# Transformer decoder layer with self-attention, cross-attention and expert feed-forward

A Trainium2 kernel in raw Bass, and a series of changes to it. Each change is traced through the code, then its result is given.

Self-attention runs in a loop of `STEPS` iterations, each with four units (two heads times two batches) of eight key tiles, 32 tiles in all. For each tile the tensor engine's `scores` fills one of three two-bank slots of `ps`. One tile in four is exponentiated straight into `ring` by the scalar engine and multiplied by `eslab` on the pool engine, while the other three are added to `slab` by the vector engine and then exponentiated in place. `weighted` accumulates each unit in bank 6 or 7, `heads` and `turn` copy and transpose the sums, and `finish` divides by the denominators and keeps the largest reciprocal in `low`, which decides whether the fallback path runs. The engines are ordered by running counts on semaphores such as `qk_done`, `add_done`, `fexp_done`, `factor_done`, `pv_done`, `turned` and `finished`, and warm-up matmuls supply the first `turned` and `pv_done` increments.

## The inputs

The reference program's inputs, by name, type and shape:

~~~text
x: float32 [2, 1024, 256]
ctx_768: float32 [2, 64, 192]
L0_attn_Wqkv: float32 [768, 256]
L0_attn_Wout: float32 [256, 256]
L0_attn_Wpos: float32 [16, 4]
L0_attn_coeffs: float32 [4, 101]
L0_xattn_w_q: float32 [256, 1024]
L0_xattn_w_k: float32 [192, 1024]
L0_xattn_w_v: float32 [192, 1024]
L0_xattn_w_out: float32 [1024, 256]
L0_xattn_b_out: float32 [256]
L0_ffn_w_gate_w: float32 [256, 8]
L0_ffn_w_gate_b: float32 [8]
L0_ffn_W1: float32 [8, 256, 64]
L0_ffn_b1: float32 [8, 64]
L0_ffn_W2: float32 [8, 64, 256]
L0_ffn_b2: float32 [8, 256]
~~~

## The kernel

This version passes the check below. Parts that the changes do not touch are left out, as marked.

~~~python
from contextlib import ExitStack
import concourse.bass as bass
from concourse import mybir
F32 = mybir.dt.float32
BF16 = mybir.dt.bfloat16
U32 = mybir.dt.uint32
I32 = mybir.dt.int32
ALU = mybir.AluOpType
ACT = mybir.ActivationFunctionType
AX = mybir.AxisListType
P = 128
B, S, D = 2, 1024, 256
TPB = S // P
NT = B * TPB
TOK = B * S
CC = D // P
H, DH = 16, 16
SCALE = DH ** -0.5
RES, TAPS, NF = 128, 101, 4
LINE = 2 * S
SLAB = S + (TPB - 1) * P
XH, XD = 16, 64
KV, DC = 64, 192
XSCALE = XD ** -0.5
HKV = XH * KV
NK = XH * XD // P
E, SUB = 8, 64
NM = E * SUB // P
TOPK, KSEL = 2, S // 2
LN_EPS, DEN_EPS = 1e-5, 1e-6
SHIFT_ROW = 6 * DH
STACK = SHIFT_ROW + 1
AHEAD = 5
UNITS = 4
STEPS = H // 2
TILES = UNITS * TPB
FACTOR_TILES = 2
ESLAB = S + (FACTOR_TILES - 1) * P
ASLAB = SLAB - FACTOR_TILES * P
LOW_SUM = 2.0 ** -80
HALF = TPB // 2
FPOS = 1
BANKS = 8
XBUF = 5
FIN_AT, TURN_AT = 3, 5
UMARGIN = 1.05
Q_ROWS = {1: [(0, 1, 1), (4, 2, 1)], 2: [(1, 2, 2)], 3: [(2, 1, 1)]}
K_ROWS = {1: [(0, 3, 1)], 2: [(3, 2, 1)], 3: [(5, 1, 1)]}
class Counter:
    def __init__(self, eng, sem):
        self.eng, self.sem, self.n = eng, sem, 0
    def __call__(self, ins):
        self.n += 1
        ins.then_inc(self.sem, 1)
        self.eng.wait_ge(self.sem, self.n)
def decoder_layer(nc, x, ctx_in, w_qkv, w_o, w_pos, coeffs, xw_q, xw_k, xw_v, xw_o, xb_o,
                  gate_w, gate_b, ffn_w1, ffn_b1, ffn_w2, ffn_b2, out):
    with ExitStack() as stack:
        def sb(name, shape, dt=F32):
            return stack.enter_context(nc.sbuf_tensor(name, shape, dt))
        def sem(name):
            return stack.enter_context(nc.semaphore(name))
        ps = stack.enter_context(nc.psum_tensor("ps", [P, BANKS, 512], F32))
# ... lines 64 to 70 left out
        hid = big[:, :].rearrange("p (m t) -> p m t", m=NM)
        ring = sb("ring", [P, TPB, S])
        side = sb("side", [P, 7936])
        v_st = sb("v_st", [P, UNITS, TPB, 32])
# ... lines 75 to 78 left out
        xvw = sb("xvw", [P, B, NK, D])
        ident = sb("ident", [P, P])
        anti = sb("anti", [P, P])
        ones = sb("ones", [P, P])
        bo_bc = sb("bo_bc", [P, D])
        st = sb("st", [P, 4, 6])
# ... lines 85 to 168 left out
        d_q = nc.dram_tensor("d_q", (7, H * DH, TOK), BF16, kind="Internal").ap()
        d_k = nc.dram_tensor("d_k", (7, H * DH, TOK), BF16, kind="Internal").ap()
        d_line = nc.dram_tensor("d_line", (H, LINE), F32, kind="Internal").ap()
        d_max = nc.dram_tensor("d_max", (2, S), BF16, kind="Internal").ap()
        d_eline = nc.dram_tensor("d_eline", (H, LINE), F32, kind="Internal").ap()
# ... lines 174 to 183 left out
        EXP_LINE = 8
        PARTS_OUT = sum(2 * len(runs) for rows in (Q_ROWS, K_ROWS) for runs in rows.values())
# ... lines 186 to 201 left out
        def turns(name, g):
            return [(name, (g, c), "act") for c in range(CC)]
# ... lines 204 to 217 left out
        TURN_LAG, OUT_LAG = 3, 4
# ... lines 219 to 233 left out
        for kind, k in plan:
            if kind == "wo":
                jobs += turns("oT", k) + [("wo", 2 * k + i, "dve") for i in range(2)]
            elif kind in ("norm2T", "norm3T"):
                jobs += turns(kind, k)
            elif kind == "logits":
                jobs += [("xl", (k, hf), "dve") for hf in range(2)]
            elif kind == "probs":
                jobs += [("xpT", (k, hf), "act") for hf in range(2)]
            elif kind == "out":
                jobs += [("xo", k, "dve")]
        jobs += [("gate", 0, "act"), ("gateT", 0, "dve")]
# ... lines 246 to 258 left out
        took = {"act": act_took, "dve": dve_took}
        def taken(eng, j):
            who = jobs[j][2]
            eng.wait_ge(took[who], sum(k[2] == who for k in jobs[:j + 1]))
        def bank(j):
            return ps[:, j % BANKS, :]
        def job(pe, name, key):
            j = index[name, key]
            if j >= BANKS:
                taken(pe, j - BANKS)
            return bank(j)
        def result(eng, name, key):
            j = index[name, key]
            eng.wait_ge(job_done, j + 1)
            return bank(j)
        def after(eng, name, key):
            eng.wait_ge(job_done, index[name, key] + 1)
        lnr_at = [(g // 2) * S + 512 * (1 - g % 2) for g in range(4)]
        slot_of = [g % 3 for g in range(TILES)]
        pv_pos = [h + k for h in range(0, TILES, HALF) for k in (0, 2, 3, FPOS)]
        rank = {g: i for i, g in enumerate(pv_pos)}
        FACTORS, ADDS = TILES // HALF, TILES - TILES // HALF
        key_tile = [(2, 0, 3, 4, 5, 1, 6, 7)[g % TPB] for g in range(TILES)]
        def is_factor(g):
            return g % HALF == FPOS
        def factors_to(g):
            return (g + HALF - FPOS) // HALF
        def slot_before(g):
            k = g - 1
            while slot_of[k % TILES] != slot_of[g % TILES]:
                k -= 1
            return k
        def read_out(eng, it, g):
            if is_factor(g):
                eng.wait_ge(fexp_done, it * FACTORS + factors_to(g))
            else:
                eng.wait_ge(add_done, it * ADDS + (g + 1 - factors_to(g)))
        def ring_free(eng, it, g):
            eng.wait_ge(pv_done, it * TILES + rank[g] + 1)
        block = stack.enter_context(nc.Block())
        @block.sync
        def _(sp):
            sp.dma_start(w_nat, w_qkv.rearrange("(a p) c -> p a c", p=P)).then_inc(w_in, 16)
            sp.dma_start(wo_nat, w_o.rearrange("(a p) c -> p a c", p=P)).then_inc(w_in, 16)
            for g in range(4):
                sp.dma_start(xt[:, 4 * g:4 * g + 4, :],
                             x.rearrange("b (t p) c -> p (b t) c", p=P)[:, 4 * g:4 * g + 4, :]).then_inc(x_in[g], 16)
            for w_sb, w in ((wk_nat, xw_k), (wv_nat, xw_v)):
                sp.dma_start(w_sb[:, 0, :], w[0:P, :]).then_inc(xw_in, 16)
# ... lines 308 to 316 left out
            for half, rows, dst in ((1, K_ROWS, d_k), (0, Q_ROWS, d_q)):
                sp.wait_ge(part3_done, 8 * (2 - half))
                for e in range(2):
                    for part, runs in rows.items():
                        for first, n, step in runs:
                            to = dst[first:first + step * (n - 1) + 1:step, e * P:(e + 1) * P, :].rearrange("r q t -> q r t")
                            frm = parts[half][:, e, part - 1, :].unsqueeze(1).broadcast_to([P, n, TOK])
                            sp.dma_start(to, frm).then_inc(parts_out, 16)
# ... lines 325 to 329 left out
            def load_products(head, u, b, done):
                for dst, src in ((st_q, d_q), (st_k, d_k)):
                    v = bass.AP(tensor=src.tensor, offset=head * (DH * TOK) + b * S,
                                ap=[[H * DH * TOK, 6], [TOK, DH], [1, S]])
                    sp.dma_start(dst[0:SHIFT_ROW, u, :], v).then_inc(done, 16)
            def load_stack(head, u):
                load_products(head, u, u % 2, stack_in[u])
                v = bass.AP(tensor=d_q.tensor, offset=6 * H * DH * TOK + head * (DH * TOK) + (u % 2) * S,
                            ap=[[TOK, 1], [1, S]])
                sp.dma_start(st_q[SHIFT_ROW:STACK, u, :], v).then_inc(stack_in[u], 16)
            def load_slab(dst, src, head, at, n, done):
                v = bass.AP(tensor=src.tensor, offset=head * LINE + at, ap=[[1, P], [1, n]])
                sp.dma_start(dst, v).then_inc(done, 16)
            for u in range(UNITS):
                load_stack(u // 2, u)
                if u % 2 == 0:
                    load_slab(slab[:, u // 2, :], d_line, u // 2, FACTOR_TILES * P, ASLAB, slab_in[u // 2])
                    load_slab(eslab[:, u // 2, :], d_eline, u // 2, 0, ESLAB, eslab_in[u // 2])
            with sp.Fori(0, STEPS - 1) as it:
                for u in range(UNITS):
                    sp.wait_ge(qk_done, it * TILES + TPB * (u + 1))
                    load_stack(it * 2 + 2 + u // 2, u)
                    if u % 2 == 1:
                        sp.wait_ge(add_done, it * ADDS + ADDS // UNITS * (u + 1))
                        load_slab(slab[:, u // 2, :], d_line, it * 2 + 2 + u // 2, FACTOR_TILES * P, ASLAB, slab_in[u // 2])
                        sp.wait_ge(factor_done, it * FACTORS + FACTORS // UNITS * (u + 1))
                        sp.sem_inc(load_go, 1)
                        load_slab(eslab[:, u // 2, :], d_eline, it * 2 + 2 + u // 2, 0, ESLAB, eslab_in[u // 2])
            sp.wait_ge(general_known, 1)
            with sp.If(sp.value_load(general[0:1, 0:1], min_val=0, max_val=1) > 0):
                with sp.Fori(0, H) as h:
                    for b in range(B):
                        n = h * B + (b + 1)
                        sp.wait_ge(g_fin, n)
                        load_products(h, 0, b, g_in)
                        load_slab(slab_g, d_line, h, 0, SLAB, g_in)
                        sp.wait_ge(g_max, n)
                        with nc.allow_non_contiguous_dma("a column of maxima to a row"):
                            sp.dma_start(d_max.rearrange("a (t p) -> p a t", p=P), mx_p[:, :, :]).then_inc(g_maxout, 16)
# ... lines 369 to 384 left out
        def _(pool):
            step = Counter(pool, pool_step)
            for m in (ident, anti):
                step(pool.memset(m[:, :], 0.0))
            step(pool.affine_select(out=ident[:, :], in_=ident[:, :], compare_op=ALU.not_equal, fill=1.0,
                                    base=0, pattern=[[-1, P]], channel_multiplier=1))
            pool.sem_inc(const_ready, 1)
            step(pool.affine_select(out=anti[:, :], in_=anti[:, :], compare_op=ALU.not_equal, fill=1.0,
                                    base=1 - P, pattern=[[1, P]], channel_multiplier=1))
            pool.sem_inc(const_ready, 1)
            step(pool.iota(ramp, pattern=[[1, RES]], base=0, channel_multiplier=-1, allow_small_or_imprecise_dtypes=True))
            step(pool.tensor_scalar(ramp, ramp, 0.0, None, ALU.max))
            step(pool.tensor_scalar(ramp, ramp, 1.0 / (RES - 1), None, ALU.mult))
            step(pool.memset(biasT, 0.0))
            step(pool.memset(onehot, 1.0))
            for at, base, way in ((0, (RES - 1) * (S - 1), -1), (S, RES - 1, 1)):
# ... lines 401 to 403 left out
                step(pool.affine_select(out=part, in_=part, compare_op=ALU.is_ge, fill=0.0, base=(S - 1) // 2 - base,
                                        pattern=[[-way * (RES - 1), S]], channel_multiplier=S - 1))
            pool.sem_inc(const_ready, 1)
            step(pool.memset(kbd, 0.0))
            step(pool.memset(vbd, 0.0))
            pool.sem_inc(const_ready, 1)
            step(pool.memset(norm_sel, 1.0))
            for e in range(2):
                part = norm_sel[:, e, :]
                step(pool.affine_select(out=part, in_=part, compare_op=ALU.is_ge, fill=0.0, base=P * e,
                                        pattern=[[-DH, 32]], channel_multiplier=1))
                step(pool.affine_select(out=part, in_=part, compare_op=ALU.is_ge, fill=0.0, base=DH - 1 - P * e,
                                        pattern=[[DH, 32]], channel_multiplier=-1))
            step(pool.memset(gw_sb[:, :, :], 0.0))
            step(pool.memset(ones[:, :], 1.0))
            pool.sem_inc(const_ready, 1)
            after(pool, "xa", 7)
            after(pool, "vT", 1)
            step(pool.memset(v_all[:, :, :, DH:32], 0.0))
            pool.memset(v_all[:, :, :, DH:DH + 1], 1.0).then_inc(v_zeroed, 1)
            for i, (half, n, e) in enumerate(proj_order):
                taken(pool, index["proj", (half, n, e)])
                pool.wait_ge(part2_done, i + 1)
                p_ = parts[half][:, e, :, n * 512:(n + 1) * 512]
                pool.tensor_tensor(p_[:, 2, :], resid[:, i % 4, :], p_[:, 1, :], ALU.subtract).then_inc(part3_done, 1)
            pool.wait_ge(v_zeroed, 1)
            after(pool, "norm", 7)
            pool.wait_ge(parts_out, 16 * PARTS_OUT)
            step(pool.memset(st_k[SHIFT_ROW:STACK, :, :], -1.0))
            pool.sem_inc(const_ready, 1)
            def stage(head, u):
                b = u % 2
                return pool.tensor_copy(v_st[:, u, :, :], v_all[:, b * TPB:(b + 1) * TPB, :, :].rearrange(
                    "p t h d -> p t (h d)")[:, :, bass.ds(head * 32, 32)])
            taken(pool, index["v", NT // 2 - 1])
            for u in range(UNITS - 1):
                stage(u // 2, u).then_inc(v_staged, 1)
            def attention(it, last=False):
                for k in range(FACTORS):
                    g, u = k * HALF + FPOS, k * HALF // TPB
                    if k % 4 == 0:
                        pool.wait_ge(eslab_in[u // 2], it * 16 + 16)
                    pool.wait_ge(fexp_done, it * FACTORS + (k + 1))
                    r_ = ring[:, g % TPB, :]
                    jt = key_tile[g]
                    pool.tensor_tensor(r_, r_, eslab[:, u // 2, jt * P:jt * P + S], ALU.mult).then_inc(factor_done, 1)
                    if k % 2 == 0 and (u == 0 or not last):
                        pool.wait_ge(pv_done, it * TILES + TPB * (u + 1))
                        pool.sem_inc(stage_go, 1)
                        stage(it * 2 + (1 if u == 0 else 2 + (u - 1) // 2), (u - 1) % UNITS).then_inc(v_staged, 1)
            with pool.Fori(0, STEPS - 1) as it:
                attention(it)
            attention(STEPS - 1, last=True)
            pool.wait_ge(general_known, 1)
            with pool.If(pool.value_load(general[0:1, 0:1], min_val=0, max_val=1) > 0):
                pool.memset(st_k[SHIFT_ROW:SHIFT_ROW + 2, 0, :], -1.0).then_inc(g_rows, 1)
                with pool.Fori(0, H) as h:
                    for b in range(B):
                        pool.wait_ge(g_fin, h * B + (b + 1))
                        pool.sem_inc(stage_go, 1)
                        pool.tensor_copy(v_st[:, 0, :, :], v_all[:, b * TPB:(b + 1) * TPB, :, :].rearrange(
                            "p t h d -> p t (h d)")[:, :, bass.ds(h * 32, 32)]).then_inc(g_v, 1)
# ... lines 466 to 479 left out
            step(pool.affine_select(out=blk, in_=blk, compare_op=ALU.is_ge, fill=0.0, base=7,
                                    pattern=[[8, 16], [0, 8]], channel_multiplier=-1))
            step(pool.iota(expw, pattern=[[-1, E]], base=E, channel_multiplier=0, allow_small_or_imprecise_dtypes=True))
            step(pool.iota(r_s[:, 12:13].bitcast(I32), pattern=[[0, 1]], base=0, channel_multiplier=1))
            pool.sem_inc(ffn_const, 1)
            for kind, k in plan:
                if kind == "norm2":
# ... lines 487 to 495 left out
        def _(act):
# ... lines 497 to 503 left out
            def copy(name, key, dst, **kw):
                act.activation(dst, result(act, name, key), ACT.Copy, **kw).then_inc(act_took, 1)
            def turned_group(name, g):
                for c in range(CC):
                    copy(name, (g, c), lnT[:, c, g * 512:(g + 1) * 512])
# ... lines 509 to 518 left out
            for n in range(2):
                b_ = result(act, "kT", n)
                for hl in range(2):
                    rows = slice(64 * hl, 64 * hl + 64)
                    for b in range(B):
                        ins = act.activation(kbd[rows, b * NK + 4 * n:b * NK + 4 * n + 4, 64 * hl:64 * hl + 64],
                                             b_[rows, :].rearrange("p (k c) -> p k c", k=4)[:, :, b * KV:(b + 1) * KV],
                                             ACT.Copy)
                        ins.then_inc(act_took if hl and b else act_step, 1)
            turned_group("lnT", 2)
            taken(act, index["line", 0])
            act.activation(eline_sb, line_sb, ACT.Exp).then_inc(act_step, 1)
            wqT_f = wqT.rearrange("p a b -> p (a b)")
            for n in range(4):
# ... lines 533 to 540 left out
            def second_part(i):
                half, n, e = proj_order[i]
                taken(act, index["proj", (half, n, e)])
                act.activation(parts[half][:, e, 1, n * 512:(n + 1) * 512], resid[:, i % 4, :], ACT.Copy).then_inc(part2_done, 1)
            def bound(n):
                b_ = result(act, "norm", 4 + n)
                if n == 0:
                    act.wait_ge(kmax_done, 1)
                act.activation(bound_sb[:, n * 512:(n + 1) * 512], b_[0:H, :], ACT.Sqrt,
                               scale=head_s[:, 4 + n // 2:5 + n // 2]).then_inc(act_took, 1)
            for i, (half, n, e) in enumerate(proj_order):
                act.activation(parts[half][:, e, 0, n * 512:(n + 1) * 512], result(act, "proj", (half, n, e)), ACT.Copy,
                               scale=SCALE if half == 0 else 1.0).then_inc(part1_done, 1)
                if i:
                    second_part(i - 1)
                if e == 1 and i // 2 - 1 >= 4:
                    bound(i // 2 - 5)
            second_part(15)
            bound(3)
            act.wait_ge(v_zeroed, 1)
            for n in range(NT // 2):
                act.activation(v_all[:, 2 * n:2 * n + 2, :, 0:DH],
                               result(act, "v", n).rearrange("p (t h d) -> p t h d", t=2, h=H),
                               ACT.Copy).then_inc(act_took, 1)
            def heads(o):
                return act.activation(o_sb[:, o, :], ps[:, 6 + o, 0:D], ACT.Copy).then_inc(heads_out, 1)
            with act.Fori(0, STEPS) as it:
                for k in range(FACTORS):
                    g = k * HALF
                    act.wait_ge(qk_done, it * TILES + g + FPOS + 1)
                    ring_free(act, it, g + FPOS)
                    slot = slot_of[g + FPOS]
                    act.activation(ring[:, (g + FPOS) % TPB, :],
                                   ps[:, 2 * slot:2 * slot + 2, :].rearrange("p a b -> p (a b)"), ACT.Exp).then_inc(fexp_done, 1)
                    for first in (g, g + 2, g + 3):
                        act.wait_ge(add_done, it * ADDS + (first + 1 - factors_to(first)))
                        r_ = ring[:, first % TPB, :]
                        act.activation(r_, r_, ACT.Exp).then_inc(exp_done, 1)
                    if k % 2 == 0:
                        u = g // TPB
                        act.wait_ge(pv_done, it * TILES + TPB * (u + 1))
                        heads((u - 1) % 2)
            act.wait_ge(pv_done, (STEPS * UNITS + 1) * TPB)
            heads(1)
            act.wait_ge(general_known, 1)
            with act.If(act.value_load(general[0:1, 0:1], min_val=0, max_val=1) > 0):
                with act.Fori(0, H) as h:
                    for b in range(B):
                        for jt in range(TPB):
                            act.wait_ge(g_add, h * (B * 2 * TPB) + (b * 2 * TPB + TPB + jt + 1))
                            r_ = ring[:, jt % 2, :]
                            act.activation(r_, r_, ACT.Exp).then_inc(g_exp, 1)
                        act.wait_ge(g_pv, h * B + (b + 1))
                        act.activation(o_sb[:, 0, :], ps[:, 6, 0:D], ACT.Copy).then_inc(g_heads, 1)
            for kind, k in plan:
                if kind == "wo":
                    turned_group("oT", k)
                elif kind in ("norm2T", "norm3T"):
                    turned_group(kind, k)
                elif kind == "logits":
                    act.wait_ge(centred, 2 * k + 2)
                    v = xp[:, k % XBUF, :]
                    act.activation(v, v, ACT.Exp, scale=XSCALE).then_inc(xexp_done, 1)
                elif kind == "probs":
                    for hf in range(2):
                        copy("xpT", (k, hf), xpT[:, k % 3, hf * 512:(hf + 1) * 512])
            copy("gate", 0, gT)
            act.wait_ge(gcentred, 1)
            act.activation(gates[:, 1, :], gates[:, 0, :], ACT.Exp).then_inc(gexp_done, 1)
            for m, n in w1_order:
                act.activation(hid[:, m, n * 512:(n + 1) * 512], result(act, "w1", (m, n)), ACT.Gelu,
                               bias=b1_sb[:, m:m + 1]).then_inc(act_took, 1)
        @block.tensor
        def _(pe):
            def end(ins):
                ins.then_inc(job_done, 1)
            def turn4(name, key, ins_):
                b_ = job(pe, name, key)
                for src, m, at in ins_:
                    last = pe.transpose(b_[0:src.shape[1], at:at + P], src, m[:, :])
                end(last)
            def turn_norm(name, kind, g, m, back=False):
                i_ = ln_order.index((kind, g))
                pe.wait_ge(ln_done, i_ + 1)
                for c in range(CC):
                    turn4(name, (g, c), [(xn[:, i_ % 2, i, c * P:(c + 1) * P], m, (3 - i if back else i) * P)
                                         for i in range(4)])
            def cross_weights(w, name, n):
                b_ = job(pe, name, n)
                for i in range(4):
                    k = 4 * n + i
                    pe.matmul(b_[:, i * P:(i + 1) * P], w[:, 0, k * P:(k + 1) * P], ctxT[:, 0, :],
                              start=True, stop=False, skip_group_check=True)
                    last = pe.matmul(b_[:, i * P:(i + 1) * P], w[0:DC - P, 1, k * P:(k + 1) * P], ctxT[0:DC - P, 1, :],
                                     start=False, stop=True, skip_group_check=True)
                end(last)
            def cross_keys(n):
                c, b, k0 = n // 4, n // 2 % 2, 4 * (n % 2)
                b_ = job(pe, "xa", n)
                for i in range(4):
                    last = pe.matmul(b_[:, i * P:(i + 1) * P], wqT[:, k0 + i, c * P:(c + 1) * P], kbd[:, b * NK + k0 + i, :],
                                     start=True, stop=True, skip_group_check=True)
                end(last)
# ... lines 644 to 695 left out
            def norm(k):
                pe.wait_ge(sq_done, 2 * k + 2)
                b_ = job(pe, "norm", k)
                for e in range(2):
                    last = pe.matmul(b_[0:32, :], norm_sel[:, e, :], sq[:, (2 * k + e) % 4, :],
                                     start=(e == 0), stop=(e == 1))
                end(last)
            for i, (half, n, e) in enumerate(proj_order):
                b_ = job(pe, "proj", (half, n, e))
                src = lnTr if half else lnT
                for c in range(CC):
                    last = pe.matmul(b_, wT[:, c, half * D + e * P:half * D + (e + 1) * P],
# ... lines 708 to 712 left out
            for n in range(NT // 2):
                b_ = job(pe, "v", n)
                for i in range(2):
                    for c in range(CC):
                        last = pe.matmul(b_[:, i * D:(i + 1) * D], lnTr[:, c, (2 * n + i) * P:(2 * n + i + 1) * P],
                                         wT[:, c, 2 * D:3 * D], start=(c == 0), stop=(c == CC - 1), skip_group_check=True)
                end(last)
            def scores(it, g):
                gi = g % TILES
                u, jt = gi // TPB, key_tile[gi]
                if gi % TPB == 0:
                    pe.wait_ge(stack_in[u], it * 48 + 48 * (1 + g // TILES))
                if slot_before(g) >= 0:
                    read_out(pe, it, slot_before(g))
                for q in range(2):
                    last = pe.matmul(ps[:, 2 * slot_of[gi] + q, :], st_k[0:STACK, u, jt * P:(jt + 1) * P],
                                     st_q[0:STACK, u, q * 512:(q + 1) * 512], start=True, stop=True)
                last.then_inc(qk_done, 1)
            def weighted(it, i):
                g = pv_pos[i]
                u, o = i // TPB, i // TPB % 2
                if i % TPB == 0:
                    pe.wait_ge(v_staged, it * UNITS + u + 1)
                    pe.wait_ge(finished, it * UNITS + u + 1)
                if is_factor(g):
                    pe.wait_ge(factor_done, it * FACTORS + g // HALF + 1)
                else:
                    pe.wait_ge(exp_done, it * ADDS + (g + 1 - factors_to(g)))
                for c in range(4):
                    last = pe.matmul(ps[32 * c:32 * c + 32, 6 + o, 0:D], v_st[:, u, key_tile[g], :],
                                     ring[:, g % TPB, c * D:(c + 1) * D],
                                     start=(i % TPB == 0), stop=(i % TPB == TPB - 1), skip_group_check=True)
                last.then_inc(pv_done, 1)
            def turn(wait, o):
                pe.wait_ge(heads_out, wait)
                for t in range(2):
                    last = pe.transpose(ps[:, 6 + o, D + t * P:D + (t + 1) * P], o_sb[:, o, t * P:(t + 1) * P], ident[:, :])
                last.then_inc(turned, 1)
            def attention(it, last=False):
                for i in range(TILES):
                    if i + AHEAD < TILES or not last:
                        scores(it, i + AHEAD)
                    weighted(it, i)
                    if i % TPB == TURN_AT:
                        turn(it * UNITS + (i // TPB + 1), (i // TPB + 1) % 2)
            taken(pe, index["v", NT // 2 - 1])
            pe.wait_ge(const_ready, 6)
            for i in range(2):
                for t in range(2):
                    at = (1 - i) * D + t * P
                    last = pe.matmul(ps[:, 6 + i, at:at + P], ones[:, :], ones[:, :], start=True, stop=True,
                                     skip_group_check=True)
                last.then_inc(*((turned, 1), (pv_done, TPB))[i])
            for g in range(AHEAD):
                scores(0, g)
            with pe.Fori(0, STEPS - 1) as it:
                attention(it)
            attention(STEPS - 1, last=True)
            turn(STEPS * UNITS + 1, 1)
            pe.wait_ge(worst_done, 1)
            pe.transpose(ps[0:1, 0, 0:P], worst[:, 0:1], ident[:, :]).then_inc(worst_turned, 1)
            pe.wait_ge(general_known, 1)
            with pe.If(pe.value_load(general[0:1, 0:1], min_val=0, max_val=1) > 0):
                pe.wait_ge(g_rows, 1)
                with pe.Fori(0, H) as h:
                    for b in range(B):
# ... lines 779 to 781 left out
                        for qt in range(TPB):
                            if qt >= 2:
                                pe.wait_ge(g_add, base + (qt - 1))
                            for q in range(2):
                                last = pe.matmul(ps[:, 2 * (qt % 2) + q, :], st_q[0:SHIFT_ROW, 0, qt * P:(qt + 1) * P],
                                                 st_k[0:SHIFT_ROW, 0, q * 512:(q + 1) * 512], start=True, stop=True)
                            last.then_inc(g_qk, 1)
                        pe.wait_ge(g_row, n * 16)
                        pe.wait_ge(g_v, n)
                        for jt in range(TPB):
                            pe.wait_ge(g_add, base + (TPB + jt - 1))
                            for q in range(2):
                                last = pe.matmul(ps[:, 2 * (jt % 2) + q, :], st_k[0:SHIFT_ROW + 2, 0, jt * P:(jt + 1) * P],
                                                 st_q[0:SHIFT_ROW + 2, 0, q * 512:(q + 1) * 512], start=True, stop=True)
                            last.then_inc(g_qk, 1)
                            pe.wait_ge(g_exp, h * (B * TPB) + (b * TPB + jt + 1))
                            for c in range(4):
                                last = pe.matmul(ps[32 * c:32 * c + 32, 6, 0:D], v_st[:, 0, jt, :],
                                                 ring[:, jt % 2, c * D:(c + 1) * D],
                                                 start=(jt == 0), stop=(jt == TPB - 1), skip_group_check=True)
                        last.then_inc(g_pv, 1)
                        pe.wait_ge(g_heads, n)
                        for t in range(2):
                            last = pe.transpose(ps[:, 6, D + t * P:D + (t + 1) * P], o_sb[:, 0, t * P:(t + 1) * P], ident[:, :])
                        last.then_inc(g_turned, 1)
                pe.wait_ge(g_fin, H * B + 1)
# ... lines 808 to 851 left out
            def hidden(key):
                m, n = key
                b_ = job(pe, "w1", key)
                for c in range(CC):
                    last = pe.matmul(b_, w1[:, c, m * P:(m + 1) * P], lnT[:, c, n * 512:(n + 1) * 512],
                                     start=(c == 0), stop=(c == CC - 1))
                end(last)
            def second(t):
                b_ = job(pe, "w2", t)
                for m in range(NM):
                    pe.matmul(b_[:, 0:D], hid[:, m, t * P:(t + 1) * P], w2[:, m, :], start=(m == 0), stop=False)
                end(pe.matmul(b_[:, 0:D], sel_f[:, (t % TPB) * P:(t % TPB + 1) * P], b2x[:, t // TPB, :],
                              start=False, stop=True))
# ... lines 865 to 890 left out
        def _(dve):
# ... lines 892 to 919 left out
            def first_norm(g):
                dve.wait_ge(x_in[g], 16)
                layer_norm("norm1", g)
            def take_back(g):
                for c in range(CC):
                    dve.tensor_copy(lnTr[:, c, lnr_at[g]:lnr_at[g] + 512], result(dve, "lnTr", (g, c))).then_inc(dve_took, 1)
# ... lines 926 to 952 left out
            for i, (half, n, e) in enumerate(proj_order):
# ... lines 954 to 957 left out
                dve.scalar_tensor_tensor(out=resid[:, i % 4, :], in0=bank(index["proj", (half, n, e)]),
                                         scalar=SCALE if half == 0 else 1.0, in1=p1, op0=ALU.mult,
                                         op1=ALU.subtract).then_inc(dve_took, 1)
                if i >= 4:
# ... lines 962 to 970 left out
            def finish(col, n, b):
                heads = ps[:, 6 + b, D:2 * D].rearrange("p (t c d) -> p t c d", t=2, c=4)
                dve.wait_ge(turned, n + 1)
                dve.reciprocal(rs[:, :, :], heads[:, :, :, DH]).then_inc(attn_step, 1)
                dve.wait_ge(attn_step, n * 2 + 1)
                dve.tensor_tensor(low[:, :, :], low[:, :, :], rs[:, :, :], ALU.max).then_inc(attn_step, 1)
                dst = o_all[:, b * TPB:(b + 1) * TPB, :].rearrange("p (c t) k -> p t c k", t=2)[:, :, :, bass.ds(col, DH)]
                dve.tensor_tensor(dst, heads[:, :, :, 0:DH], rs[:, :, :].unsqueeze(3).broadcast_to([P, 2, 4, DH]),
                                  ALU.mult).then_inc(finished, 1)
                dve.wait_ge(attn_step, n * 2 + 2)
            step(dve.memset(low[:, :, :], 0.0))
            with dve.Fori(0, STEPS) as it:
                for g in range(TILES):
                    if is_factor(g):
                        continue
                    u, jt = g // TPB, key_tile[g]
                    if g % (2 * TPB) == 0:
                        dve.wait_ge(slab_in[u // 2], it * 16 + 16)
                    dve.wait_ge(qk_done, it * TILES + g + 1)
                    ring_free(dve, it, g)
                    at = (jt - FACTOR_TILES) * P
                    dve.tensor_tensor(ring[:, g % TPB, :],
                                      ps[:, 2 * slot_of[g]:2 * slot_of[g] + 2, :].rearrange("p a b -> p (a b)"),
                                      slab[:, u // 2, at:at + S], ALU.add).then_inc(add_done, 1)
                    if g % TPB == FIN_AT:
                        finish((it * 2 + u // 2) * DH, it * UNITS + u, u % 2)
            for b in range(B):
                dve.wait_ge(finished, STEPS * UNITS + b)
                finish(H * DH, STEPS * UNITS + b, b)
            dve.wait_ge(finished, STEPS * UNITS + B)
            step(dve.tensor_reduce(worst[:, 0:1], low[:, :, :].rearrange("p a b -> p (a b)"), AX.X, ALU.max))
            dve.sem_inc(worst_done, 1)
            dve.wait_ge(worst_turned, 1)
            step(dve.tensor_reduce(worst[0:1, 1:2], ps[0:1, 0, 0:P], AX.X, ALU.max))
            dve.tensor_scalar(general[:, :], worst[0:1, 1:2], 1.0 / LOW_SUM, None, ALU.is_gt).then_inc(general_known, 1)
            dve.wait_ge(general_known, 1)
            with dve.If(dve.value_load(general[0:1, 0:1], min_val=0, max_val=1) > 0):
                dve.sem_inc(g_fin, 1)
                with dve.Fori(0, H) as h:
                    for b in range(B):
# ... lines 1011 to 1013 left out
                        for qt in range(TPB):
                            dve.wait_ge(g_qk, base + (qt + 1))
                            if qt:
                                dve.wait_ge(g_step, s0 + qt)
                            dve.tensor_tensor(ring[:, qt % 2, :],
                                              ps[:, 2 * (qt % 2):2 * (qt % 2) + 2, :].rearrange("p a b -> p (a b)"),
                                              slab_g[:, qt * P:qt * P + S], ALU.add).then_inc(g_add, 1)
                            dve.wait_ge(g_add, base + (qt + 1))
                            dve.tensor_reduce(mx[:, qt:qt + 1], ring[:, qt % 2, :], AX.X, ALU.max).then_inc(g_step, 1)
                        dve.wait_ge(g_step, s0 + TPB)
                        dve.tensor_copy(mx_p[:, 0, :], mx[:, :]).then_inc(g_step, 1)
# ... lines 1025 to 1028 left out
                        for jt in range(TPB):
                            dve.wait_ge(g_qk, base + (TPB + jt + 1))
                            dve.tensor_tensor(ring[:, jt % 2, :],
                                              ps[:, 2 * (jt % 2):2 * (jt % 2) + 2, :].rearrange("p a b -> p (a b)"),
                                              slab_g[:, jt * P:jt * P + S], ALU.add).then_inc(g_add, 1)
                        heads = ps[:, 6, D:2 * D].rearrange("p (t c d) -> p t c d", t=2, c=4)
                        dve.wait_ge(g_turned, n)
                        dve.reciprocal(rs[:, :, :], heads[:, :, :, DH]).then_inc(g_step, 1)
# ... lines 1037 to 1043 left out
            def sums(t):
                dve.wait_ge(xexp_done, t + 1)
                step(dve.tensor_reduce(x_s[:, 1, t % 8, :], xp[:, t % XBUF, :].rearrange("p (h k) -> p h k", k=KV),
                                       AX.X, ALU.add))
                dve.reciprocal(x_s[:, 1, t % 8, :], x_s[:, 1, t % 8, :]).then_inc(xrecip_done, 1)
            def finish_tile(t):
                if t >= 4:
                    dve.wait_ge(stored[t % 4], 16 * (t // 4))
                dve.tensor_tensor(o_out[:, t % 4, 0:D], result(dve, "w2", t)[:, 0:D], xt[:, t, :], ALU.add).then_inc(out_done, 1)
                dve.wait_ge(out_done, t + 1)
                dve.sem_inc(dve_took, 1)
# ... lines 1055 to 1089 left out
            def wide(v):
                return v.unsqueeze(2).broadcast_to([P, NT, E])
# ... lines 1092 to 1157 left out
_INS = ["x", "ctx_768", "L0_attn_Wqkv", "L0_attn_Wout", "L0_attn_Wpos", "L0_attn_coeffs", "L0_xattn_w_q",
        "L0_xattn_w_k", "L0_xattn_w_v", "L0_xattn_w_out", "L0_xattn_b_out", "L0_ffn_w_gate_w", "L0_ffn_w_gate_b",
        "L0_ffn_W1", "L0_ffn_b1", "L0_ffn_W2", "L0_ffn_b2"]
_OUTS = [((B, S, D), "float32")]
def kernel(**inputs):
# ... lines 1163 to 1168 left out
    for name in _INS:
        a = _np.ascontiguousarray(inputs[name])
        arrays[f"in_{name}_dram"] = a
        args.append(nc.dram_tensor(f"in_{name}_dram", a.shape, _mybir.dt.from_np(a.dtype), kind="ExternalInput").ap())
    for i, (shape, dtype) in enumerate(_OUTS):
        dt = _mybir.dt.from_np(_np.dtype(dtype))
        args.append(nc.dram_tensor(f"out_{i}_dram", shape, dt, kind="ExternalOutput").ap())
# ... lines 1176 to 1180 left out
~~~

## The check

Each version is built for the chip and then run in the instruction-level simulator with its race detector on. The run must end, and the outputs must be finite and agree with the reference within bounds. A version can fail by a data race (a PSUM bank conflict among them), a semaphore race, a deadlock, NaN or inf, wrong values, a read of memory that it has not written, or a refusal by the build. The simulator fills memory that was never written with NaN and refuses most reads of bytes that still belong to an earlier tile.

## Change 1, to the kernel above

~~~diff
--- before.py
+++ after.py
@@ -30,7 +30,7 @@
 LN_EPS, DEN_EPS = 1e-5, 1e-6
 SHIFT_ROW = 6 * DH
 STACK = SHIFT_ROW + 1
-AHEAD = 5
+AHEAD = 6
 UNITS = 4
 STEPS = H // 2
 TILES = UNITS * TPB
@@ -39,10 +39,8 @@
 ASLAB = SLAB - FACTOR_TILES * P
 LOW_SUM = 2.0 ** -80
 HALF = TPB // 2
-FPOS = 1
 BANKS = 8
 XBUF = 5
-FIN_AT, TURN_AT = 3, 5
 UMARGIN = 1.05
 Q_ROWS = {1: [(0, 1, 1), (4, 2, 1)], 2: [(1, 2, 2)], 3: [(2, 1, 1)]}
 K_ROWS = {1: [(0, 3, 1)], 2: [(3, 2, 1)], 3: [(5, 1, 1)]}
@@ -275,14 +273,12 @@
             eng.wait_ge(job_done, index[name, key] + 1)
         lnr_at = [(g // 2) * S + 512 * (1 - g % 2) for g in range(4)]
         slot_of = [g % 3 for g in range(TILES)]
-        pv_pos = [h + k for h in range(0, TILES, HALF) for k in (0, 2, 3, FPOS)]
+        pv_pos = [g - 3 if g % HALF == 3 else g + 1 for g in range(TILES)]
         rank = {g: i for i, g in enumerate(pv_pos)}
         FACTORS, ADDS = TILES // HALF, TILES - TILES // HALF
-        key_tile = [(2, 0, 3, 4, 5, 1, 6, 7)[g % TPB] for g in range(TILES)]
+        key_tile = [{0: 0, HALF: 1}.get(g % TPB, g % TPB + 1 if g % TPB < HALF else g % TPB) for g in range(TILES)]
         def is_factor(g):
-            return g % HALF == FPOS
-        def factors_to(g):
-            return (g + HALF - FPOS) // HALF
+            return g % HALF == 0
         def slot_before(g):
             k = g - 1
             while slot_of[k % TILES] != slot_of[g % TILES]:
@@ -290,9 +286,9 @@
             return k
         def read_out(eng, it, g):
             if is_factor(g):
-                eng.wait_ge(fexp_done, it * FACTORS + factors_to(g))
+                eng.wait_ge(fexp_done, it * FACTORS + (g // HALF + 1))
             else:
-                eng.wait_ge(add_done, it * ADDS + (g + 1 - factors_to(g)))
+                eng.wait_ge(add_done, it * ADDS + (g - g // HALF))
         def ring_free(eng, it, g):
             eng.wait_ge(pv_done, it * TILES + rank[g] + 1)
         block = stack.enter_context(nc.Block())
@@ -415,7 +411,6 @@
                 step(pool.affine_select(out=part, in_=part, compare_op=ALU.is_ge, fill=0.0, base=DH - 1 - P * e,
                                         pattern=[[DH, 32]], channel_multiplier=-1))
             step(pool.memset(gw_sb[:, :, :], 0.0))
-            step(pool.memset(ones[:, :], 1.0))
             pool.sem_inc(const_ready, 1)
             after(pool, "xa", 7)
             after(pool, "vT", 1)
@@ -440,7 +435,7 @@
                 stage(u // 2, u).then_inc(v_staged, 1)
             def attention(it, last=False):
                 for k in range(FACTORS):
-                    g, u = k * HALF + FPOS, k * HALF // TPB
+                    g, u = k * HALF, k * HALF // TPB
                     if k % 4 == 0:
                         pool.wait_ge(eslab_in[u // 2], it * 16 + 16)
                     pool.wait_ge(fexp_done, it * FACTORS + (k + 1))
@@ -567,14 +562,14 @@
             with act.Fori(0, STEPS) as it:
                 for k in range(FACTORS):
                     g = k * HALF
-                    act.wait_ge(qk_done, it * TILES + g + FPOS + 1)
-                    ring_free(act, it, g + FPOS)
-                    slot = slot_of[g + FPOS]
-                    act.activation(ring[:, (g + FPOS) % TPB, :],
-                                   ps[:, 2 * slot:2 * slot + 2, :].rearrange("p a b -> p (a b)"), ACT.Exp).then_inc(fexp_done, 1)
-                    for first in (g, g + 2, g + 3):
-                        act.wait_ge(add_done, it * ADDS + (first + 1 - factors_to(first)))
-                        r_ = ring[:, first % TPB, :]
+                    act.wait_ge(qk_done, it * TILES + g + 1)
+                    ring_free(act, it, g)
+                    act.activation(ring[:, g % TPB, :],
+                                   ps[:, 2 * slot_of[g]:2 * slot_of[g] + 2, :].rearrange("p a b -> p (a b)"),
+                                   ACT.Exp).then_inc(fexp_done, 1)
+                    for first, n in ((g + 1, 1), (g + 2, 2)):
+                        act.wait_ge(add_done, it * ADDS + (first + n - 1 - first // HALF))
+                        r_ = ring[:, first % TPB:first % TPB + n, :]
                         act.activation(r_, r_, ACT.Exp).then_inc(exp_done, 1)
                     if k % 2 == 0:
                         u = g // TPB
@@ -736,8 +731,8 @@
                     pe.wait_ge(finished, it * UNITS + u + 1)
                 if is_factor(g):
                     pe.wait_ge(factor_done, it * FACTORS + g // HALF + 1)
-                else:
-                    pe.wait_ge(exp_done, it * ADDS + (g + 1 - factors_to(g)))
+                elif g % HALF < 3:
+                    pe.wait_ge(exp_done, it * FACTORS * 2 + g // HALF * 2 + g % HALF)
                 for c in range(4):
                     last = pe.matmul(ps[32 * c:32 * c + 32, 6 + o, 0:D], v_st[:, u, key_tile[g], :],
                                      ring[:, g % TPB, c * D:(c + 1) * D],
@@ -753,14 +748,14 @@
                     if i + AHEAD < TILES or not last:
                         scores(it, i + AHEAD)
                     weighted(it, i)
-                    if i % TPB == TURN_AT:
+                    if i % TPB == 4:
                         turn(it * UNITS + (i // TPB + 1), (i // TPB + 1) % 2)
             taken(pe, index["v", NT // 2 - 1])
             pe.wait_ge(const_ready, 6)
             for i in range(2):
                 for t in range(2):
                     at = (1 - i) * D + t * P
-                    last = pe.matmul(ps[:, 6 + i, at:at + P], ones[:, :], ones[:, :], start=True, stop=True,
+                    last = pe.matmul(ps[:, 6 + i, at:at + P], ident[:, :], ident[:, :], start=True, stop=True,
                                      skip_group_check=True)
                 last.then_inc(*((turned, 1), (pv_done, TPB))[i])
             for g in range(AHEAD):
@@ -984,7 +979,7 @@
                     if is_factor(g):
                         continue
                     u, jt = g // TPB, key_tile[g]
-                    if g % (2 * TPB) == 0:
+                    if g % (2 * TPB) == 1:
                         dve.wait_ge(slab_in[u // 2], it * 16 + 16)
                     dve.wait_ge(qk_done, it * TILES + g + 1)
                     ring_free(dve, it, g)
@@ -992,7 +987,7 @@
                     dve.tensor_tensor(ring[:, g % TPB, :],
                                       ps[:, 2 * slot_of[g]:2 * slot_of[g] + 2, :].rearrange("p a b -> p (a b)"),
                                       slab[:, u // 2, at:at + S], ALU.add).then_inc(add_done, 1)
-                    if g % TPB == FIN_AT:
+                    if g % TPB == 1:
                         finish((it * 2 + u // 2) * DH, it * UNITS + u, u % 2)
             for b in range(B):
                 dve.wait_ge(finished, STEPS * UNITS + b)
~~~

It moves the factor tile to the start of each group of four, raises AHEAD to six, exponentiates two of each group's three added tiles in one activation, and feeds the warm-up matmuls from ident while dropping the memset of ones. Two things are to be checked: whether read_out counts every reader of a slot before scores rewrites it, and whether the warm-up values give finish nonzero, finite denominators for rs and low.

Tile g uses slot `g % 3`, two banks of `ps`. Factor tiles are now 0, 4, 8 and so on, read by the scalar engine with one `fexp_done` each; the rest are read by the vector engine's add with one `add_done` each. For a factor tile, `g // HALF + 1` counts tiles 0, 4, ..., g. For an added tile, `g - g // HALF` is g + 1 tiles less g // 4 + 1 factors. Both counts include the reader of the tile that `slot_before` names, so the slots hold.

The warm-up for `i = 0` writes bank 6, columns `D` to `2 * D - 1`, and raises `turned` to 1. That admits `finish` with `n = 0`, `b = 0`, on those columns. `ident` times `ident` is the identity, so partition p holds a single 1 per 128-column block, at column p. The denominators are columns 16, 48, 80 and 112 of each block. On partitions 16, 48, 80 and 112 one of the four is 1; on the other 124 partitions all are 0. `dve.reciprocal(rs[:, :, :], heads[:, :, :, DH])` writes inf there, and `ALU.max` carries it into `low`.

Verdict: it produces NaN or inf.

Result: the version produced NaN or inf.

~~~text
NonfiniteError: rs has 1016 nonfinite elements, 99.21875%
~~~

## Change 2, to the kernel above

~~~diff
--- before.py
+++ after.py
@@ -984,7 +984,7 @@
                     if is_factor(g):
                         continue
                     u, jt = g // TPB, key_tile[g]
-                    if g % (2 * TPB) == 0:
+                    if g % (2 * TPB) == 1:
                         dve.wait_ge(slab_in[u // 2], it * 16 + 16)
                     dve.wait_ge(qk_done, it * TILES + g + 1)
                     ring_free(dve, it, g)
@@ -992,7 +992,7 @@
                     dve.tensor_tensor(ring[:, g % TPB, :],
                                       ps[:, 2 * slot_of[g]:2 * slot_of[g] + 2, :].rearrange("p a b -> p (a b)"),
                                       slab[:, u // 2, at:at + S], ALU.add).then_inc(add_done, 1)
-                    if g % TPB == FIN_AT:
+                    if g % TPB == 1:
                         finish((it * 2 + u // 2) * DH, it * UNITS + u, u % 2)
             for b in range(B):
                 dve.wait_ge(finished, STEPS * UNITS + b)
~~~

It changes the tile positions in the vector engine's attention loop at which slab_in is waited for and finish is called, both to remainder one. Two things are to be checked: whether finish is reached once per unit so that finished meets the waits in weighted, and whether each read of slab follows a wait on slab_in for its load.

`FPOS` is 1 and `HALF` is 4, so `is_factor` holds at g = 1, 5, 9, ..., 29, and there the loop takes `continue` before both tests. `g % TPB == 1` selects 1, 9, 17 and 25, all factor tiles, so `finish` is not reached inside the loop. `finished` stays at 0, while `weighted` at `i = 0` waits for 1: a deadlock is in store.

`g % (2 * TPB) == 1` selects 1 and 17, which are skipped too, so the wait on `slab_in` is not executed. At g = 0 the vector engine waits for `qk_done` at 1, given by `scores(0, 0)`, and for `pv_done` at `rank[0] + 1`, which is 1 where the warm-up gave 8. The add then reads `slab[:, 0, 0:1024]`. `scores` waited on `stack_in[0]`, a different load of the same queue, and the Trainium skill, "DMA: Bandwidth & Descriptors", states that completion is not FIFO per issuing engine. Nothing orders the slab load before this add. The add needs no `weighted`, so this race is met before the deadlock.

Verdict: it fails with a data race.

Result: the version failed with a data race.

~~~text
RaceCondition: Single-core race (core 0)
READ(side) without proper synchronization with prior op WRITE(side) that updates slab_in0 to 16, but this READ only waited on slab_in0 >= 0. The prior op is SDMA packets on HWDGE queue of SP (qSPDynamicHW) engines 0,1,2,3,4,5,6,7,8,9,10,11,12,13,14,15 (#38 on engine 0).
Prior Instruction I-98 :  SP DMACopy out=[dt.float32@side_set:[[7936, 128], [1, 1664]]] in=[dt.float32@d_line_set+256:[[1, 128], [1, 1664]]] queue=qSPDynamicHW mode=Copy oob_is_err=True cce_op=AluOpType.bypass single_packet=False ant_dge_precooked=True  update:S[slab_in0]+=16
Current Instruction I-3855 : DVE TensorTensor wait:S[pv_done]>=R[DVE_tmp_3851] out=[dt.float32@ring_set:[[8192, 128], [1, 1024]]] in=[dt.float32@ps_set:[[4096, 128], [1, 1024]], dt.float32@side_set:[[7936, 128], [1, 1024]]] op=AluOpType.add  update:S[add_done]++1
~~~

## Change 3, to the kernel above

This one passes the check and is taken as given; a later change starts from it.

~~~diff
--- before.py
+++ after.py
@@ -353,7 +353,6 @@
                         sp.wait_ge(add_done, it * ADDS + ADDS // UNITS * (u + 1))
                         load_slab(slab[:, u // 2, :], d_line, it * 2 + 2 + u // 2, FACTOR_TILES * P, ASLAB, slab_in[u // 2])
                         sp.wait_ge(factor_done, it * FACTORS + FACTORS // UNITS * (u + 1))
-                        sp.sem_inc(load_go, 1)
                         load_slab(eslab[:, u // 2, :], d_eline, it * 2 + 2 + u // 2, 0, ESLAB, eslab_in[u // 2])
             sp.wait_ge(general_known, 1)
             with sp.If(sp.value_load(general[0:1, 0:1], min_val=0, max_val=1) > 0):
~~~

## Change 4, to the kernel above

~~~diff
--- before.py
+++ after.py
@@ -30,7 +30,7 @@
 LN_EPS, DEN_EPS = 1e-5, 1e-6
 SHIFT_ROW = 6 * DH
 STACK = SHIFT_ROW + 1
-AHEAD = 5
+AHEAD = 6
 UNITS = 4
 STEPS = H // 2
 TILES = UNITS * TPB
@@ -275,14 +275,12 @@
             eng.wait_ge(job_done, index[name, key] + 1)
         lnr_at = [(g // 2) * S + 512 * (1 - g % 2) for g in range(4)]
         slot_of = [g % 3 for g in range(TILES)]
-        pv_pos = [h + k for h in range(0, TILES, HALF) for k in (0, 2, 3, FPOS)]
+        pv_pos = [g - 3 if g % HALF == 3 else g + 1 for g in range(TILES)]
         rank = {g: i for i, g in enumerate(pv_pos)}
         FACTORS, ADDS = TILES // HALF, TILES - TILES // HALF
-        key_tile = [(2, 0, 3, 4, 5, 1, 6, 7)[g % TPB] for g in range(TILES)]
+        key_tile = [{0: 0, HALF: 1}.get(g % TPB, g % TPB + 1 if g % TPB < HALF else g % TPB) for g in range(TILES)]
         def is_factor(g):
-            return g % HALF == FPOS
-        def factors_to(g):
-            return (g + HALF - FPOS) // HALF
+            return g % HALF == 0
         def slot_before(g):
             k = g - 1
             while slot_of[k % TILES] != slot_of[g % TILES]:
@@ -290,9 +288,9 @@
             return k
         def read_out(eng, it, g):
             if is_factor(g):
-                eng.wait_ge(fexp_done, it * FACTORS + factors_to(g))
+                eng.wait_ge(fexp_done, it * FACTORS + (g // HALF + 1))
             else:
-                eng.wait_ge(add_done, it * ADDS + (g + 1 - factors_to(g)))
+                eng.wait_ge(add_done, it * ADDS + (g - g // HALF))
         def ring_free(eng, it, g):
             eng.wait_ge(pv_done, it * TILES + rank[g] + 1)
         block = stack.enter_context(nc.Block())
@@ -440,7 +438,7 @@
                 stage(u // 2, u).then_inc(v_staged, 1)
             def attention(it, last=False):
                 for k in range(FACTORS):
-                    g, u = k * HALF + FPOS, k * HALF // TPB
+                    g, u = k * HALF, k * HALF // TPB
                     if k % 4 == 0:
                         pool.wait_ge(eslab_in[u // 2], it * 16 + 16)
                     pool.wait_ge(fexp_done, it * FACTORS + (k + 1))
@@ -567,14 +565,14 @@
             with act.Fori(0, STEPS) as it:
                 for k in range(FACTORS):
                     g = k * HALF
-                    act.wait_ge(qk_done, it * TILES + g + FPOS + 1)
-                    ring_free(act, it, g + FPOS)
-                    slot = slot_of[g + FPOS]
-                    act.activation(ring[:, (g + FPOS) % TPB, :],
-                                   ps[:, 2 * slot:2 * slot + 2, :].rearrange("p a b -> p (a b)"), ACT.Exp).then_inc(fexp_done, 1)
-                    for first in (g, g + 2, g + 3):
-                        act.wait_ge(add_done, it * ADDS + (first + 1 - factors_to(first)))
-                        r_ = ring[:, first % TPB, :]
+                    act.wait_ge(qk_done, it * TILES + g + 1)
+                    ring_free(act, it, g)
+                    act.activation(ring[:, g % TPB, :],
+                                   ps[:, 2 * slot_of[g]:2 * slot_of[g] + 2, :].rearrange("p a b -> p (a b)"),
+                                   ACT.Exp).then_inc(fexp_done, 1)
+                    for first, n in ((g + 1, 1), (g + 2, 2)):
+                        act.wait_ge(add_done, it * ADDS + (first + n - 1 - first // HALF))
+                        r_ = ring[:, first % TPB:first % TPB + n, :]
                         act.activation(r_, r_, ACT.Exp).then_inc(exp_done, 1)
                     if k % 2 == 0:
                         u = g // TPB
@@ -736,8 +734,8 @@
                     pe.wait_ge(finished, it * UNITS + u + 1)
                 if is_factor(g):
                     pe.wait_ge(factor_done, it * FACTORS + g // HALF + 1)
-                else:
-                    pe.wait_ge(exp_done, it * ADDS + (g + 1 - factors_to(g)))
+                elif g % HALF < 3:
+                    pe.wait_ge(exp_done, it * FACTORS * 2 + g // HALF * 2 + g % HALF)
                 for c in range(4):
                     last = pe.matmul(ps[32 * c:32 * c + 32, 6 + o, 0:D], v_st[:, u, key_tile[g], :],
                                      ring[:, g % TPB, c * D:(c + 1) * D],
@@ -753,7 +751,7 @@
                     if i + AHEAD < TILES or not last:
                         scores(it, i + AHEAD)
                     weighted(it, i)
-                    if i % TPB == TURN_AT:
+                    if i % TPB == 4:
                         turn(it * UNITS + (i // TPB + 1), (i // TPB + 1) % 2)
             taken(pe, index["v", NT // 2 - 1])
             pe.wait_ge(const_ready, 6)
@@ -984,7 +982,7 @@
                     if is_factor(g):
                         continue
                     u, jt = g // TPB, key_tile[g]
-                    if g % (2 * TPB) == 0:
+                    if g % (2 * TPB) == 1:
                         dve.wait_ge(slab_in[u // 2], it * 16 + 16)
                     dve.wait_ge(qk_done, it * TILES + g + 1)
                     ring_free(dve, it, g)
@@ -992,7 +990,7 @@
                     dve.tensor_tensor(ring[:, g % TPB, :],
                                       ps[:, 2 * slot_of[g]:2 * slot_of[g] + 2, :].rearrange("p a b -> p (a b)"),
                                       slab[:, u // 2, at:at + S], ALU.add).then_inc(add_done, 1)
-                    if g % TPB == FIN_AT:
+                    if g % TPB == 1:
                         finish((it * 2 + u // 2) * DH, it * UNITS + u, u % 2)
             for b in range(B):
                 dve.wait_ge(finished, STEPS * UNITS + b)
~~~

It moves the factor tile to the start of each group of four, raises AHEAD to six, exponentiates two added tiles in one activation, and shifts the finish and turn points. Two things are to be checked: whether the exp_done counts in weighted cover every ring tile it reads, and whether scores, finish, heads and turn can always proceed without waiting on each other in a cycle.

Per group k the scalar engine runs two in-place `ACT.Exp`: tile 4k + 1 after `add_done` 3k + 1, then tiles 4k + 2 and 4k + 3 together after 3k + 3. `exp_done` gains 2 per group, 16 per iteration. `pv_pos` takes 4k + 1, 4k + 2, 4k + 3, 4k. The first waits for 2k + 1 and the second for 2k + 2; the third follows the second on the same engine and shares its activation. Tile 4k waits for `factor_done` k + 1, its own multiply. Every tile is covered.

Number positions i in an iteration. `finish` of unit u follows the add of tile 8u + 1 and needs the turn at 8u - 4, or the warm-up's `turned`. `heads` follows tile 8u + 3 and needs `pv_done` 8u + 8, which with the initial 8 is position 8u - 1. The turn at 8u + 4 needs that `heads`. `scores` at i needs tile i + 3 read (at 26, 27 and 28 it is tiles 30, 31 and 29, scored by 25 and behind the turn at 20): tile 8u + 2, behind `finish`, at 8u - 1; tile 8u + 4, behind `heads`, at 8u + 1. Ring places free eight positions back. Each wait points to an earlier position, so no circle closes.

Verdict: it passes the check.

Result: the version passed the check.

## Change 5, on top of change 3

~~~diff
--- before.py
+++ after.py
@@ -290,9 +290,9 @@
             return k
         def read_out(eng, it, g):
             if is_factor(g):
-                eng.wait_ge(fexp_done, it * FACTORS + factors_to(g))
+                eng.wait_ge(fexp_done, it * FACTORS + (g // HALF + 1))
             else:
-                eng.wait_ge(add_done, it * ADDS + (g + 1 - factors_to(g)))
+                eng.wait_ge(add_done, it * ADDS + (g - g // HALF))
         def ring_free(eng, it, g):
             eng.wait_ge(pv_done, it * TILES + rank[g] + 1)
         block = stack.enter_context(nc.Block())
~~~

It rewrites the two thresholds in read_out, replacing the factors_to expressions with counts built from g // HALF. Two things are to be checked: whether the fexp_done threshold includes the activation that reads tile g for every factor tile, and whether the add_done threshold includes the addition that reads tile g for every other tile before scores overwrites its ps slot.

`FPOS` is 1, so the factor tiles are g = 4k + 1. For them `g // HALF + 1` is k + 1, which counts tiles 1, 5, ..., g and includes the activation that reads tile g. The `fexp_done` threshold holds.

The added tiles are 4k, 4k + 2 and 4k + 3. Through 4k + 2 there are 3k + 2 adds and through 4k + 3 there are 3k + 3, and `g - g // HALF` gives those numbers. Through tile 4k there are 3k + 1 adds, but the expression gives 3k, which leaves out the add of tile 4k itself.

`scores(0, 3)`, issued in the `AHEAD` loop, takes slot 0, and `slot_before(3)` is 0. Its `read_out` waits for `add_done` at 0, true from the start. The tensor engine therefore writes banks 0 and 1 of `ps` unordered against the vector engine's add of tile 0, which reads the same two banks on all partitions. The Trainium skill, "PSUM — Partial Sum Buffer", states that two engines on one bank and quadrant at once raise an error and that the reader mostly gets wrong data.

Verdict: it fails with a data race.

Result: the version failed with a data race.

~~~text
PsumBankConflict: PSUM bank conflict (core 0): DVE READ(ps) and the earlier PE WRITE(ps) both use PSUM bank 0, partitions 0-31, and nothing orders them: the earlier instruction is PE instruction #276 and engine DVE is only synchronized with PE instructions through #271. Two engines may not access one 2048-byte PSUM bank within the same 32-partition quadrant at the same time, reads included and whether or not their bytes overlap (here partitions 0-127 on PE and 0-127 on DVE): the bank is one single-ported RAM per partition and the hardware does not arbitrate. On trn2 the NEFF runs to completion and NRT reports TRAINIUM_NC_ERROR_TYPE_PSUM_COLLISION (NRT_EXEC_COMPLETED_WITH_ERR, code 1004), a colliding read can return corrupted data and a colliding Activation or DVE write is mostly dropped; measured for every pairing of a PE write, an Activation read or write and a DVE read or write in one block, clean across quadrants and across banks. Order the two with a semaphore wait, or put them on different banks. (neuron-cc's scheduler fences such pairs, in a pass concourse does not run; Tile serializes the accesses to each PSUM bank.)
[cut]
~~~
